# A change to a kernel

A Trainium2 kernel in Tile for eight cores. Each change is traced through the code before it is run; then its result is given, and at the end why.

## The inputs

From the reference program:

~~~python
kernel_name = 'mk_prb_d1_jaxref_r8_17d8d5'
_drawn_inputs = setup_float32
def setup_float32(seed: int=0):
    np.random.seed(seed)
    _w = jnp.asarray
    def _L0_attn_setup():
        import jax, jax.numpy as jnp
        import numpy as np
        D_MODEL = 128
        NUM_HEADS = 16
        D_HEAD = 64
        N_CTX = 256
        BATCH = 4
        NEG_INF = -10000000000.0
        key = jax.random.key(0)
        k1, k2, k3, k4, k5 = jax.random.split(key, 5)
        s = 1.0 / np.sqrt(D_MODEL).astype(np.float32)
        x = jax.random.normal(k1, (BATCH, N_CTX, D_MODEL), dtype=jnp.float32)
        W_K = jax.random.normal(k2, (NUM_HEADS, D_HEAD, D_MODEL), dtype=jnp.float32) * s
        W_Q = jax.random.normal(k3, (NUM_HEADS, D_HEAD, D_MODEL), dtype=jnp.float32) * s
        W_V = jax.random.normal(k4, (NUM_HEADS, D_HEAD, D_MODEL), dtype=jnp.float32) * s
        W_O = jax.random.normal(k5, (D_MODEL, NUM_HEADS * D_HEAD), dtype=jnp.float32) * s
        return {'x': x, 'W_K': W_K, 'W_Q': W_Q, 'W_V': W_V, 'W_O': W_O}
    _L0_attn_in = _L0_attn_setup()
    def _L0_ffn_setup():
        import jax, jax.numpy as jnp
        import numpy as np
        NUM_EXPERTS_TOTAL = 9
        TOP_K = 2
        key = jax.random.key(0)
        k0, k1, k2, k3, k4 = jax.random.split(key, 5)
        B, S, H, I = (2, 256, 128, 352)
        E = NUM_EXPERTS_TOTAL
        x = jax.random.normal(k0, (B, S, H), dtype=jnp.float32)
        Wr = jax.random.normal(k1, (H, E), dtype=jnp.float32) * 0.02
        Wg = jax.random.normal(k2, (E, H, I), dtype=jnp.float32) * 0.02
        Wu = jax.random.normal(k3, (E, H, I), dtype=jnp.float32) * 0.02
        Wd = jax.random.normal(k4, (E, I, H), dtype=jnp.float32) * 0.02
        return {'x': x, 'Wr': Wr, 'Wg': Wg, 'Wu': Wu, 'Wd': Wd}
    _L0_ffn_in = _L0_ffn_setup()
    _d = {'L0_attn_x': _L0_attn_in['x'], 'L0_attn_W_K': _L0_attn_in['W_K'], 'L0_attn_W_Q': _L0_attn_in['W_Q'], 'L0_attn_W_V': _L0_attn_in['W_V'], 'L0_attn_W_O': _L0_attn_in['W_O'], 'L0_ffn_Wr': _L0_ffn_in['Wr'], 'L0_ffn_Wg': _L0_ffn_in['Wg'], 'L0_ffn_Wu': _L0_ffn_in['Wu'], 'L0_ffn_Wd': _L0_ffn_in['Wd']}
    _x0 = _d['L0_attn_x']
    _d['L0_attn_x'] = jax.random.normal(jax.random.fold_in(jax.random.key(0), 1), (2, 1024, 128), dtype=_x0.dtype)
    del _x0
    return _d
def setup_float32(seed=0):
    import zlib
    import numpy as np
    out = dict(_drawn_inputs(seed))
    spreads = {}
    factors = {'L0_ffn_Wr': 8.0, 'L0_ffn_Wg': 8.0, 'L0_ffn_Wu': 8.0, 'L0_ffn_Wd': 8.0}
    for name, (base, spread) in spreads.items():
        noise = np.random.default_rng([zlib.crc32(name.encode()), seed]).standard_normal(out[name].shape)
        drawn = base * np.exp(spread * noise) if base else spread * noise
        out[name] = jnp.asarray(drawn.astype(out[name].dtype))
    for name, factor in factors.items():
        out[name] = (out[name] * factor).astype(out[name].dtype)
    return out
def setup_inputs():
    return {k: jnp.asarray(v).astype(jnp.bfloat16) for k, v in setup_float32(0).items()}
~~~

## The kernel

This version passes the check below.

~~~python
from concourse import bass, mybir
from concourse.libnrt import (
    PhysicalAddress,
    get_dma_mask_from_physical,
    logical_to_physical_core_id,
)
F32 = mybir.dt.float32
BF = mybir.dt.bfloat16
I32 = mybir.dt.int32
U32 = mybir.dt.uint32
AF = mybir.ActivationFunctionType
ALU = mybir.AluOpType
AX = mybir.AxisListType
ET = mybir.EngineType
CORES = 8
GROUP = 4
NE = 9
INTER = 352
N_PRE = 2
LAG = 2
SCORE_BOUND4 = 236.0
def input_shard_spec():
    heads = ("core_b", "hbm")
    return {
        "L0_attn_x": ("core_a", None, None),
        "L0_attn_W_K": (heads, None, None),
        "L0_attn_W_Q": (heads, None, None),
        "L0_attn_W_V": (heads, None, None),
        "L0_attn_W_O": (None, heads),
    }
def _engines(src, dst, want, taken):
    free = get_dma_mask_from_physical(src, dst) & ~taken
    mine = [e for e in range(16) if free >> e & 1][:want]
    assert len(mine) == want
    return sum(1 << e for e in mine)
def _chip(arm):
    rank = arm.logical % CORES
    base = arm.logical - rank
    phys = [
        logical_to_physical_core_id((base + k) % 128, arm.node_id_4, trn_type="TRN2")
        for k in range(CORES)
    ]
    assert phys[rank] == arm.pa.phys
    return rank, phys
def kernel(tc, ins, outs):
    with tc.manual_schedule(engines={ET.PE, ET.Activation, ET.DVE, ET.Pool}):
        _body(tc, ins, outs)
def _body(tc, ins, outs):
    nc = tc.nc
    x, wk, wq, wv, wo = (ins["L0_attn_" + k] for k in ("x", "W_K", "W_Q", "W_V", "W_O"))
    wr, wg, wu, wd = (ins["L0_ffn_" + k] for k in ("Wr", "Wg", "Wu", "Wd"))
    out = outs[0]
    units = [("p", e, None) for e in range(NE)] + [
        ("q", e, e + 1 if e + 1 < NE else None) for e in range(0, NE, 2)
    ]
    cw_d = nc.dram_tensor("cw_d", [NE, 256], BF)
    with (
        tc.sbuf_pool(name="cst", bufs=1) as cst,
        tc.sbuf_pool(name="wrk", bufs=3) as wrk,
        tc.sbuf_pool(name="ptp", bufs=5) as ptp,
        tc.psum_pool(name="ps_s", bufs=2) as ps_s,
        tc.psum_pool(name="ps_z", bufs=2) as ps_z,
        tc.psum_pool(name="ps_m", bufs=2) as ps_m,
        tc.collective(
            replica_groups=[list(range(CORES))],
            shared_outs=[
                (recv := cst.tile([128, GROUP, 256], BF, name="recv"))[:],
                (gath := cst.tile([128, CORES, 256], BF, name="gath"))[:],
            ],
            sems=2,
        ) as cc,
    ):
        xs = cst.tile([128, 8, 128], BF, name="xs")
        xflat = x[0]
        wqs = cst.tile([128, 2, 128], BF, name="wqs")
        wks = cst.tile([128, 2, 128], BF, name="wks")
        wvs = cst.tile([128, 2, 128], BF, name="wvs")
        wos = cst.tile([128, 256], BF, name="wos")
        def load_x(eng, h):
            eng.dma_start(
                out=xs[:, 4 * h : 4 * h + 4, :],
                in_=xflat[512 * h : 512 * h + 512, :].rearrange("(p t) d -> p t d", p=128),
            )
        def load_w(eng, s, w):
            eng.dma_start(out=s[:], in_=w.rearrange("(i j) h d -> (j h) i d", j=2))
        load_x(nc.sync, 0)
        load_w(nc.scalar, wqs, wq)
        load_w(nc.sync, wks, wk)
        load_x(nc.scalar, 1)
        load_w(nc.sync, wvs, wv)
        nc.sync.dma_start(out=wos[:], in_=wo[:, :])
        pid = nc.sync.partition_id()
        xm = cst.tile([128, 2, 128], BF, name="xm")
        nc.sync.dma_start(
            out=xm[:],
            in_=xflat[bass.ds((pid % GROUP) * 256, 256), :].rearrange("(p t) d -> p t d", p=128),
        )
        wrs = cst.tile([128, NE], BF, name="wrs")
        nc.sync.dma_start(out=wrs[:], in_=wr[:, :])
        wgs = cst.tile([128, NE, INTER], BF, name="wgs")
        nc.sync.dma_start(out=wgs[:], in_=wg.rearrange("e d i -> d e i"))
        wus = cst.tile([128, NE, INTER], BF, name="wus")
        nc.sync.dma_start(out=wus[:], in_=wu.rearrange("e d i -> d e i"))
        wds = cst.tile([128, NE, 3, 128], BF, name="wds")
        nc.sync.dma_start(
            out=wds[:, :, 0:2, :], in_=wd[:, 0:256, :].rearrange("e (p c) h -> p e c h", c=2)
        )
        nc.sync.dma_start(
            out=wds[0:96, :, 2, :], in_=wd[:, 256:352, :].rearrange("e p h -> p e h")
        )
        nc.scalar.preload_act_table_set("natural_log_exp_and_others")
        wtile = cst.tile([128, 512], BF, name="wtile")
        nc.vector.memset(wtile[:], 0.0)
        cwp = cst.tile([128, 2, 128], BF, name="cwp")
        nc.vector.memset(cwp[:], 0.0)
        ident = cst.tile([128, 128], BF, name="ident")
        nc.gpsimd.memset(ident[:], 1.0)
        nc.gpsimd.affine_select(
            out=ident[:], in_=ident[:], pattern=[[1, 128]], compare_op=ALU.is_equal,
            fill=0.0, base=0, channel_multiplier=-1,
        )
        eps = cst.tile([128, 1], F32, name="eps")
        nc.gpsimd.memset(eps[:], 1e-5)
        ones_b = cst.tile([128, 128], BF, name="ones_b")
        nc.gpsimd.memset(ones_b[:], 1.0 / 128.0)
        ones_f = cst.tile([128, 1], F32, name="ones_f")
        nc.gpsimd.memset(ones_f[:], 1.0)
        vaug = cst.tile([128, 8, 4, 65], BF, name="vaug")
        nc.gpsimd.memset(vaug[:, :, :, 64:65], 1.0)
        iota9 = cst.tile([128, NE], F32, name="iota9")
        nc.gpsimd.iota(iota9[:], pattern=[[1, NE]], base=0, channel_multiplier=0,
                       allow_small_or_imprecise_dtypes=True)
        def warm(n, size=512):
            wp = ps_z.tile([128, 512], F32, name="z")
            for _ in range(n):
                nc.tensor.matmul(wp[:, 0:size], lhsT=wtile[:, 0:128], rhs=wtile[:, 0:size], start=True, stop=True)
        wqkT = cst.tile([128, 2, 2, 128], BF, name="wqkT")
        wvoT = cst.tile([128, 2, 2, 128], BF, name="wvoT")
        wvT, woT = wvoT[:, 0], wvoT[:, 1]
        xnT = cst.tile([128, 1024], BF, name="xnT")
        st = cst.tile([128, 10, 6], F32, name="st")
        mv = cst.tile([128, 10, 2], F32, name="mv")
        rstd = cst.tile([128, 10], F32, name="rstd")
        xn = cst.tile([128, 8, 128], BF, name="xn")
        QT = cst.tile([128, 2, 1024], BF, name="QT")
        KT = cst.tile([128, 2, 1024], BF, name="KT")
        def stats(src, k0, k1, base):
            for t in range(k0, k1):
                nc.vector.bn_stats(st[:, t, :], src[:, t - base, :])
        def aggr(k0, k1):
            for t in range(k0, k1):
                nc.vector.bn_aggr(mv[:, t, :], st[:, t, :])
        def inv_std(k0, k1):
            nc.scalar.activation(rstd[:, k0:k1], mv[:, k0:k1, 1], AF.Ln, bias=eps[:])
            nc.scalar.activation(rstd[:, k0:k1], rstd[:, k0:k1], AF.Exp, scale=-0.5)
        def normed(eng, dst, src, k):
            eng.tensor_scalar(
                out=dst, in0=src, scalar1=mv[:, k, 0:1], scalar2=rstd[:, k : k + 1],
                op0=ALU.subtract, op1=ALU.mult,
            )
        def project(h, i, qk, eng):
            cols = slice(512 * h, 512 * h + 512)
            pp = ps_m.tile([128, 512], F32, name="m")
            nc.tensor.matmul(pp[:], lhsT=wqkT[:, qk, i, :], rhs=xnT[:, cols], start=True, stop=True)
            dst = (QT, KT)[qk]
            copy(eng, dst[:, i, cols], pp[:])
        def copy(eng, dst, src):
            if eng is nc.scalar:
                eng.copy(dst, src)
            else:
                eng.tensor_copy(dst, src)
        def values(kb, eng):
            pp = ps_m.tile([128, 2, 256], F32, name="m")
            for u in range(2):
                nc.tensor.matmul(
                    pp[:, u, :], lhsT=xnT[:, 128 * (kb + u) : 128 * (kb + u) + 128],
                    rhs=wvT.rearrange("p a b -> p (a b)"), start=True, stop=True,
                )
            copy(eng, vaug[:, kb : kb + 2, :, 0:64], pp[:].rearrange("p u (h d) -> p u h d", d=64))
        warm(4)
        pw = ps_m.tile([128, 2, 2, 128], F32, name="m")
        for k, w in enumerate((wqs, wks)):
            for i in range(2):
                nc.tensor.matmul(pw[:, k, i, :], lhsT=w[:, i, :], rhs=ident[:], start=True, stop=True)
            if k == 0:
                warm(2, 128)
        mm = ps_s.tile([128, 2, 512], F32, name="s")
        for i in range(2):
            for j in range(2):
                r = slice(64 * j, 64 * j + 64)
                nc.tensor.matmul(mm[:, j, 128 * i : 128 * i + 128], lhsT=wqs[r, i, :], rhs=wks[r, i, :],
                                 start=True, stop=True)
        stats(xs, 0, 4, 0)
        aggr(0, 4)
        inv_std(0, 4)
        nc.scalar.copy(wqkT[:], pw[:])
        mb = cst.tile([128, 2, 256], BF, name="mb")
        nc.scalar.copy(mb[:], mm[:, :, 0:256])
        stats(xs, 4, 7, 0)
        warm(2)
        warm(1, 256)
        normed(nc.gpsimd, xn[:, 3, :], xs[:, 3, :], 3)
        for t in range(3):
            normed(nc.vector, xn[:, t, :], xs[:, t, :], t)
        stats(xs, 7, 8, 0)
        aggr(4, 8)
        pts = [ps_z.tile([128, 256], F32, name="z") for _ in range(2)]
        for t in range(4):
            for u in range(2):
                nc.tensor.matmul(pts[u][:].rearrange("d (p t) -> d t p", t=4)[:, t, :], lhsT=xn[:, t, :],
                                 rhs=ident[:, 64 * u : 64 * u + 64], start=True, stop=True)
        nc.scalar.copy(xnT[:, 0:256], pts[0][:])
        nc.vector.tensor_copy(xnT[:, 256:512], pts[1][:])
        inv_std(4, 8)
        for t in range(4, 8):
            normed(nc.gpsimd, xn[:, t, :], xs[:, t, :], t)
        stats(xm, 8, 10, 8)
        aggr(8, 10)
        project(0, 0, 0, nc.vector)
        project(0, 0, 1, nc.scalar)
        warm(2)
        zn = cst.tile([128, 8, 256], BF, name="zn")
        zT = cst.tile([128, 2, 1024], BF, name="zT")
        op = cst.tile([128, GROUP, 2, 128], BF, name="op")
        def project_a(c):
            pt = ps_m.tile([128, 2, 256], BF, name="m")
            for u in range(2):
                for i in range(2):
                    nc.tensor.transpose(pt[:, i, 128 * u : 128 * u + 128],
                                        zn[:, 2 * c + u, 128 * i : 128 * i + 128], ident[:])
            nc.vector.tensor_copy(zT[:, :, 256 * c : 256 * c + 256], pt[:])
        def project_b(c):
            po = ps_m.tile([128, 2, 128], F32, name="m")
            for t in range(2):
                for i in range(2):
                    nc.tensor.matmul(
                        po[:, t, :],
                        lhsT=zT[:, i, 256 * c : 256 * c + 256].rearrange("h (p t) -> h t p", t=2)[:, t, :],
                        rhs=woT[:, i, :], start=i == 0, stop=i == 1,
                    )
            nc.vector.tensor_copy(op[:, c, :, :], po[:])
        def scores(qg, hp, kb):
            q0 = max(512 * qg, 128 * kb)
            n = 512 * qg + 512 - q0
            sp = ps_s.tile([128, 2, 512], F32, name="s")
            for j in range(2):
                r = slice(64 * j, 64 * j + 64)
                nc.tensor.matmul(sp[:, j, 0:n], lhsT=KT[r, hp, 128 * kb : 128 * kb + 128],
                                 rhs=QT[r, hp, q0 : q0 + n], start=True, stop=True)
            pt = ptp.tile([128, 2, 512], BF, name="pt")
            nc.scalar.activation(pt[:, :, 0:n], sp[:, :, 0:n], AF.Exp, scale=0.125)
            if 128 * kb >= 512 * qg:
                nc.gpsimd.affine_select(
                    out=pt[:, :, 0:128], in_=pt[:, :, 0:128], pattern=[[0, 2], [1, 128]],
                    compare_op=ALU.is_ge, fill=0.0, base=0, channel_multiplier=-1,
                )
            return pt, q0
        zps = {}
        def weigh(qg, hp, kb, pt, q0):
            if kb == 0:
                zps[qg, hp] = [ps_z.tile([128, 2, 2, 65], F32, name="z") for _ in range(2)]
            zp = zps[qg, hp]
            for qt in range(q0 // 128, 4 * qg + 4):
                w = qt - 4 * qg
                for j in range(2):
                    nc.tensor.matmul(
                        zp[w // 2][:, w % 2, j, :],
                        lhsT=pt[:, j, 128 * qt - q0 : 128 * qt - q0 + 128],
                        rhs=vaug[:, kb, 2 * hp + j, :],
                        start=kb == 0 and w % 2 == 0 and j == 0,
                        stop=kb == qt and w % 2 == 1 and j == 1,
                        skip_group_check=True,
                    )
            if kb >= 4 * qg and kb % 2:
                v = kb % 4 // 2
                rs = wrk.tile([128, 2, 2, 1], F32, name="rs")
                nc.vector.reciprocal(rs[:], zp[v][:, :, :, 64:65])
                qt = 4 * qg + 2 * v
                nc.vector.tensor_tensor(
                    out=zn[:, qt : qt + 2, 128 * hp : 128 * hp + 128].rearrange("p a (j d) -> p a j d", d=64),
                    in0=zp[v][:, :, :, 0:64],
                    in1=rs[:].to_broadcast([128, 2, 2, 64]),
                    op=ALU.mult,
                )
        okf = cst.tile([1, 4], F32, name="okf")
        oki = cst.tile([1, 1], I32, name="oki")
        g4 = cst.tile([128, 4], F32, name="g4")
        junk = cst.tile([128, 128], BF, name="junk")
        def bound0():
            gg = ps_m.tile([128, 512], F32, name="m")
            for k in range(4):
                m_h = mb[:, k % 2, 128 * (k // 2) : 128 * (k // 2) + 128]
                nc.tensor.matmul(gg[:, 128 * k : 128 * k + 128], lhsT=m_h, rhs=m_h, start=True, stop=True)
            for k in range(4):
                nc.scalar.activation(junk[:], gg[:, 128 * k : 128 * k + 128], AF.Square, accum_out=g4[:, k : k + 1])
        def weights_vo():
            pv = ps_m.tile([128, 2, 2, 128], F32, name="m")
            for i in range(2):
                nc.tensor.matmul(pv[:, 0, i, :], lhsT=wvs[:, i, :], rhs=ident[:], start=True, stop=True)
            for i in range(2):
                nc.tensor.matmul(pv[:, 1, i, :], lhsT=wos[:, 128 * i : 128 * i + 128], rhs=ident[:],
                                 start=True, stop=True)
            nc.vector.tensor_copy(wvoT[:], pv[:])
        def bound():
            g1 = ps_m.tile([128, 512], F32, name="m")
            nc.tensor.matmul(g1[0:1, 0:4], lhsT=ones_f[:], rhs=g4[:], start=True, stop=True)
            nc.vector.tensor_scalar(out=okf[:], in0=g1[0:1, 0:4], scalar1=SCORE_BOUND4, scalar2=None, op0=ALU.is_le)
            nc.vector.tensor_reduce(out=oki[:], in_=okf[:], axis=AX.X, op=ALU.min)
        def second_half():
            pt = ps_m.tile([128, 512], F32, name="m")
            for t in range(4):
                nc.tensor.matmul(pt[:].rearrange("d (p t) -> d t p", t=4)[:, t, :], lhsT=xn[:, 4 + t, :], rhs=ident[:],
                             start=True, stop=True)
            nc.vector.tensor_copy(xnT[:, 512:1024], pt[:])
        xmT = cst.tile([128, 2, 128], F32, name="xmT")
        wrc = cst.tile([128, NE], F32, name="wrc")
        lg = cst.tile([128, 2, NE], F32, name="lg")
        mx = cst.tile([128, 2, 8], F32, name="mx")
        ix = cst.tile([128, 2, 8], U32, name="ix")
        ixf = cst.tile([128, 2, 2], F32, name="ixf")
        dl = cst.tile([128, 2, 1], F32, name="dl")
        w2 = cst.tile([128, 2, 2], F32, name="w2")
        ex = cst.tile([128, 2, 1], F32, name="ex")
        den = cst.tile([128, 2, 1], F32, name="den")
        cw = cst.tile([128, 2, NE], F32, name="cw")
        c2 = cst.tile([128, 2, NE], F32, name="c2")
        xnm = cst.tile([128, 2, 128], BF, name="xnm")
        xmn = cst.tile([128, 256], BF, name="xmn")
        cwT = cst.tile([128, 256], BF, name="cwT")
        cwb = cst.tile([128, NE, 256], BF, name="cwb")
        xe = cst.tile([128, NE, 256], BF, name="xe")
        def route0():
            pt = ps_m.tile([128, 2, 128], BF, name="m")
            for t in range(2):
                nc.tensor.transpose(pt[:, t, :], xm[:, t, :], ident[:])
            nc.vector.tensor_copy(xmT[:], pt[:])
            mu = ps_m.tile([128, NE], F32, name="m")
            nc.tensor.matmul(mu[:], lhsT=ones_b[:], rhs=wrs[:], start=True, stop=True)
            nc.vector.tensor_tensor(out=wrc[:], in0=wrs[:], in1=mu[:], op=ALU.subtract)
        def route1b():
            for t in range(2):
                normed(nc.vector, xnm[:, t, :], xm[:, t, :], 8 + t)
        def route1():
            lp = ps_m.tile([128, 2, NE], F32, name="m")
            for t in range(2):
                nc.tensor.matmul(lp[:, t, :], lhsT=xmT[:, t, :], rhs=wrc[:], start=True, stop=True)
            nc.vector.tensor_copy(lg[:], lp[:])
        def route2():
            for t in range(2):
                nc.vector.max(mx[:, t, :], lg[:, t, :])
            for t in range(2):
                nc.vector.max_index(ix[:, t, :], mx[:, t, :], lg[:, t, :])
            nc.vector.tensor_sub(dl[:], mx[:, :, 1:2], mx[:, :, 0:1])
            nc.vector.tensor_copy(ixf[:], ix[:, :, 0:2])
            nc.vector.tensor_mul(dl[:], dl[:], rstd[:, 8:10].rearrange("p (t o) -> p t o", o=1))
            nc.scalar.activation(ex[:], dl[:], AF.Exp)
        def route2b():
            nc.vector.tensor_scalar(out=den[:], in0=ex[:], scalar1=1.0, scalar2=None, op0=ALU.add)
            nc.vector.reciprocal(w2[:, :, 0:1], den[:])
            nc.vector.tensor_mul(w2[:, :, 1:2], ex[:], w2[:, :, 0:1])
            for t in range(2):
                for k, dst in ((0, cw), (1, c2)):
                    nc.gpsimd.tensor_scalar(out=dst[:, t, :], in0=iota9[:], scalar1=ixf[:, t, k : k + 1],
                                            scalar2=w2[:, t, k : k + 1], op0=ALU.is_equal, op1=ALU.mult)
            nc.gpsimd.tensor_add(cwp[:, :, 0:NE], cw[:], c2[:])
        def route3():
            pt = ps_m.tile([128, 2, 128], BF, name="m")
            for t in range(2):
                nc.tensor.transpose(pt[:, t, :], xnm[:, t, :], ident[:])
            nc.vector.tensor_copy(xmn[:], pt[:].rearrange("p a b -> p (a b)"))
        def route4():
            pt = ps_m.tile([128, 2, 128], BF, name="m")
            for t in range(2):
                nc.tensor.transpose(pt[:, t, :], cwp[:, t, :], ident[:])
            nc.vector.tensor_copy(cwT[0:NE, :], pt[0:NE].rearrange("p a b -> p (a b)"))
            nc.sync.dma_start(out=cw_d[:, :], in_=cwT[0:NE, :])
            nc.sync.dma_start(
                out=cwb[:], in_=cw_d[:, :].rearrange("(o e) t -> o e t", o=1).to_broadcast([128, NE, 256])
            )
        def gated(e0, e1):
            nc.gpsimd.tensor_tensor(
                out=xe[:, e0:e1, :], in0=cwb[:, e0:e1, :],
                in1=xmn[:].rearrange("p (o t) -> p o t", o=1).to_broadcast([128, e1 - e0, 256]), op=ALU.mult,
            )
        def cols(w, e, c):
            if c == 2:
                return w[:, e, 256:352]
            return w[:, e, 0:256].rearrange("d (p c) -> d c p", c=2)[:, c, :]
        def members(unit):
            kind, a, b = unit
            if kind == "p":
                return 128, [(a, 0), (a, 1)]
            return 96, [(a, 2)] + ([(b, 2)] if b is not None else [])
        def first(dst, unit, w, rhs):
            rows, mem = members(unit)
            for k, (e, c) in enumerate(mem):
                nc.tensor.matmul(dst[0:rows, 256 * k : 256 * k + 256], lhsT=cols(w, e, c), rhs=rhs(e),
                                 start=True, stop=True)
            return rows, 256 * len(mem)
        up = {}
        def upward(n_u):
            rows, mem = members(units[n_u])
            pu = ps_m.tile([128, 512], F32, name="m")
            _, n = first(pu, units[n_u], wus, lambda e: xmn[:])
            us = cst.tile([128, 512], BF, name="us%d" % n_u)
            e0, e1 = mem[0][0], mem[-1][0]
            if e0 == e1 and len(mem) == 2:
                g = cwb[0:rows, e0 : e0 + 1, :].to_broadcast([rows, 2, 256])
            else:
                g = cwb[0:rows, e0 : e1 + 1, :]
            nc.vector.tensor_tensor(
                out=us[0:rows, 0:n].rearrange("p (k t) -> p k t", t=256),
                in0=pu[0:rows, 0:n].rearrange("p (k t) -> p k t", t=256), in1=g, op=ALU.mult,
            )
            up[n_u] = us
        S, V = nc.scalar, nc.vector
        fill = {
            0: [weights_vo, lambda: values(0, V), lambda: values(2, S)],
            1: [lambda: project(0, 1, 0, V), lambda: project(0, 1, 1, V)],
            2: [second_half, bound0],
            3: [lambda: project(1, 0, 0, V)],
            4: [route0, bound],
            5: [lambda: inv_std(8, 10), route1],
            6: [route1b],
            7: [route2],
            8: [route2b],
            9: [route3],
            10: [lambda: project(1, 0, 1, V), route4],
            11: [lambda: values(4, V)],
            12: [lambda: values(6, V)],
            13: [lambda: project(1, 1, 0, V)],
            14: [lambda: project_a(0)],
            15: [lambda: project_b(0), lambda: upward(0)],
            16: [lambda: upward(1), lambda: gated(5, 7)],
            17: [lambda: project(1, 1, 1, V), lambda: gated(7, 9)],
            18: [lambda: upward(2), lambda: project_a(1)],
            19: [lambda: upward(3), lambda: project_b(1)],
            20: [lambda: upward(4)],
            21: [lambda: upward(9)],
            22: [lambda: upward(10)],
            23: [lambda: upward(11)],
        }
        steps = [(qg, hp, kb) for qg in range(2) for hp in range(2) for kb in range(4 * qg + 4)]
        live = []
        for k, s in enumerate(steps):
            live.append(s + scores(*s))
            for f in fill.get(k, []):
                f()
            if len(live) > LAG:
                weigh(*live.pop(0))
        hid = {}
        order = [0, 1, 9, 2, 10, 3, 11, 4, 12, 5, 6, 13, 7, 8]
        flip = [0]
        def hidden(n_u):
            unit = units[n_u]
            if n_u in up:
                flip[0] ^= 1
                if flip[0]:
                    pg = ps_m.tile([128, 512], F32, name="m")
                else:
                    pg = ps_s.tile([128, 2, 512], F32, name="s")[:, 0, :]
                u_ap = up[n_u]
            else:
                pgu = ps_s.tile([128, 2, 512], F32, name="s")
                pg, u_ap = pgu[:, 0, :], pgu[:, 1, :]
            rows, n = first(pg, unit, wgs, lambda e: xmn[:])
            if n_u not in up:
                first(u_ap, unit, wus, lambda e: xe[:, e, :])
            gs = wrk.tile([128, 512], BF, name="gs")
            nc.scalar.activation(gs[0:rows, 0:n], pg[0:rows, 0:n], AF.Silu)
            hid[n_u] = rows, n, gs, u_ap
        def mult(n_u):
            rows, n, gs, u_ap = hid[n_u]
            hs = cst.tile([128, 512], BF, name="hs%d" % n_u)
            nc.vector.tensor_tensor(out=hs[0:rows, 0:n], in0=gs[0:rows, 0:n], in1=u_ap[0:rows, 0:n], op=ALU.mult)
            hid[n_u] = hs
        weigh(*live.pop(0))
        project_a(2)
        weigh(*live.pop(0))
        hidden(order[0])
        project_b(2)
        project_a(3)
        hidden(order[1])
        mult(order[0])
        project_b(3)
        mult(order[1])
        ok = nc.values_load(oki[0:1, 0:1], min_val=0, max_val=1)
        with tc.If(ok < 1):
            causal = cst.tile([128, 1920], F32, name="causal")
            nc.gpsimd.memset(causal[:], 3.0e38)
            nc.gpsimd.affine_select(
                out=causal[:], in_=causal[:], pattern=[[-1, 1920]], compare_op=ALU.is_ge,
                fill=-3.0e38, base=896, channel_multiplier=1,
            )
            with tc.For_i(0, 8, 1) as qt:
                qc = cst.tile([128, 2, 128], BF, name="qc")
                nc.vector.tensor_copy(qc[:], QT[:, :, bass.ds(qt * 128, 128)])
                for hh in range(4):
                    r = slice(64 * (hh % 2), 64 * (hh % 2) + 64)
                    sp = ps_s.tile([128, 1024], F32, name="s")
                    for k0 in range(0, 1024, 512):
                        nc.tensor.matmul(sp[:, k0 : k0 + 512], lhsT=qc[r, hh // 2, :],
                                         rhs=KT[r, hh // 2, k0 : k0 + 512], start=True, stop=True)
                    sc = cst.tile([128, 1024], F32, name="sc")
                    nc.vector.tensor_tensor(out=sc[:], in0=sp[:], in1=causal[:, bass.ds(qt * (-128) + 896, 1024)], op=ALU.min)
                    mxr = cst.tile([128, 1], F32, name="mxr")
                    nc.vector.reduce_max(mxr[:], sc[:], axis=AX.X)
                    nc.vector.tensor_scalar(out=sc[:], in0=sc[:], scalar1=mxr[:], scalar2=-3.0e38,
                                            op0=ALU.subtract, op1=ALU.max)
                    pb = cst.tile([128, 1024], BF, name="pb")
                    rsum = cst.tile([128, 1], F32, name="rsum")
                    nc.scalar.activation(pb[:], sc[:], AF.Exp, scale=0.125, accum_out=rsum[:])
                    rin = cst.tile([128, 1], F32, name="rin")
                    nc.vector.reciprocal(rin[:], rsum[:])
                    pT = cst.tile([128, 8, 128], BF, name="pT")
                    tp = ps_m.tile([128, 8, 128], BF, name="m")
                    for kb in range(8):
                        nc.tensor.transpose(tp[:, kb, :], pb[:, 128 * kb : 128 * kb + 128], ident[:])
                    nc.vector.tensor_copy(pT[:], tp[:])
                    zz = ps_z.tile([128, 64], F32, name="z")
                    for kb in range(8):
                        nc.tensor.matmul(zz[:], lhsT=pT[:, kb, :], rhs=vaug[:, kb, hh, 0:64],
                                         start=kb == 0, stop=kb == 7)
                    nc.vector.tensor_scalar(out=zn[:, bass.ds(qt, 1), 64 * hh : 64 * hh + 64],
                                            in0=zz[:].rearrange("p (o d) -> p o d", o=1), scalar1=rin[:],
                                            scalar2=None, op0=ALU.mult)
            for c in range(GROUP):
                project_a(c)
                project_b(c)
            nc.scalar.preload_act_table_set("silu_and_others")
        for arm in tc.SwitchCoreId([ET.Pool], n=512):
            rank, phys = _chip(arm)
            b = rank // GROUP
            taken, sends = 0, []
            for c in range(GROUP):
                dst = phys[GROUP * b + c]
                m = _engines(phys[rank], dst, 4, taken)
                taken |= m
                pa = PhysicalAddress.from_phys(dst)
                sends.append(bass.RemoteDMATransfer(
                    dma_engine_mask=m, srcs=[op[:, c, :, :].rearrange("p t d -> p (t d)")],
                    dsts=[bass.Dst(recv[:, rank % GROUP, :], rid=arm.pa.rid, pnc=pa.pnc, write_sem=cc.sems[0].sem)],
                ))
            cc.remote_dma_fused(sends)
        cc.wait_inc(cc.sems[0], 16, acquire=[recv[:]])
        acc = [ps_z.tile([128, 128], F32, name="z") for _ in range(2)]
        def down(n_u, stop):
            rows, mem = members(units[n_u])
            hs = hid[n_u]
            for k, (e, c) in enumerate(mem):
                for t in range(2):
                    nc.tensor.matmul(
                        acc[t][:], lhsT=hs[0:rows, 256 * k + 128 * t : 256 * k + 128 * t + 128],
                        rhs=wds[0:rows, e, c, :], start=False, stop=stop and k == len(mem) - 1,
                    )
        for t in range(2):
            nc.tensor.matmul(acc[t][:], lhsT=ident[:], rhs=xm[:, t, :], start=True, stop=False)
        for k in range(N_PRE, len(order)):
            hidden(order[k])
            if k > N_PRE:
                mult(order[k - 1])
            if k == 6:
                for src in range(GROUP):
                    for t in range(2):
                        nc.tensor.matmul(acc[t][:], lhsT=ident[:], rhs=recv[:, src, 128 * t : 128 * t + 128],
                                         start=False, stop=False)
            down(order[k - 2], False)
        mult(order[-1])
        down(order[-2], False)
        down(order[-1], True)
        res = cst.tile([128, 256], BF, name="res")
        nc.vector.tensor_copy(res[:, 0:128], acc[0][:])
        nc.scalar.copy(res[:, 128:256], acc[1][:])
        for arm in tc.SwitchCoreId([ET.Pool, ET.SP], n=512):
            rank, phys = _chip(arm)
            masks = [get_dma_mask_from_physical(p, phys[0]) for p in phys]
            pa = PhysicalAddress.from_phys(phys[0])
            cc.remote_dma(gath[:, rank, :], res[:], remote_sem=cc.sems[1], pid=pa.pnc,
                          routing_id=arm.pa.rid, dma_engine_mask=masks[rank])
            if rank == 0:
                cc.wait_inc(cc.sems[1], sum(bin(m).count("1") for m in masks), acquire=[gath[:]])
                nc.sync.dma_start(
                    out=out.rearrange("b (c p t) d -> p (b c) (t d)", c=GROUP, t=2), in_=gath[:]
                )
~~~

## The check

Each version is built for the chip and then run in the instruction-level simulator with its race detector on. The run must end, and the outputs must be finite and agree with the reference within bounds. A version can fail by a data race, a semaphore race, a deadlock, NaN or inf, wrong values, a read of memory that it has not written, or a refusal by the build. The simulator fills memory that was never written with NaN and refuses most reads of bytes that still belong to an earlier tile. Tile gives a tile its slot at its first write; tiles of one tag take their slots in the order in which the code first writes them, while other ready work may be reordered; a deadlock over slots is found when the kernel is built. The race detector takes semaphore waits and drains, with what follows from them, as order. Queue order serves between TensorE's matmuls and transposes, except in the row-tile case below; on another engine it does not order a compute instruction's write after an earlier compute instruction's read, whatever the distance. It also counts as data races, when nothing orders them, two engines on one PSUM bank and 32-partition quadrant, reads included; two matmuls from different row tiles of one tiling mode into one bank and quadrant; and two Pool instructions in which different Q7 cores both read or both write the same 16 partitions, the cores being counted from each operand's start partition. A wait on an engine's compute instruction covers its earlier compute instructions. Most reads of SBUF or PSUM bytes last written under another tensor's name are refused, padding included.

## Change 1, to the kernel above

~~~diff
--- before.py
+++ after.py
@@ -197,7 +197,14 @@
         mb = cst.tile([128, 2, 256], BF, name="mb")
         nc.scalar.copy(mb[:], mm[:, :, 0:256])
         stats(xs, 4, 7, 0)
-        warm(2)
+        pv = ps_m.tile([128, 2, 2, 128], F32, name="m")
+        for i in range(2):
+            nc.tensor.matmul(pv[:, 0, i, :], lhsT=wvs[:, i, :], rhs=ident[:], start=True, stop=True)
+        for i in range(2):
+            nc.tensor.matmul(pv[:, 1, i, :], lhsT=wos[:, 128 * i : 128 * i + 128], rhs=ident[:],
+                             start=True, stop=True)
+        nc.scalar.copy(wvoT[:], pv[:])
+        warm(1)
         warm(1, 256)
         normed(nc.gpsimd, xn[:, 3, :], xs[:, 3, :], 3)
         for t in range(3):
@@ -212,13 +219,25 @@
         nc.scalar.copy(xnT[:, 0:256], pts[0][:])
         nc.vector.tensor_copy(xnT[:, 256:512], pts[1][:])
         inv_std(4, 8)
-        for t in range(4, 8):
+        for t in range(4, 6):
             normed(nc.gpsimd, xn[:, t, :], xs[:, t, :], t)
         stats(xm, 8, 10, 8)
         aggr(8, 10)
         project(0, 0, 0, nc.vector)
         project(0, 0, 1, nc.scalar)
-        warm(2)
+        for t in range(6, 8):
+            normed(nc.vector, xn[:, t, :], xs[:, t, :], t)
+        gg = ps_z.tile([128, 512], F32, name="z")
+        for k in range(4):
+            m_h = mb[:, k % 2, 128 * (k // 2) : 128 * (k // 2) + 128]
+            nc.tensor.matmul(gg[:, 128 * k : 128 * k + 128], lhsT=m_h, rhs=m_h, start=True, stop=True)
+        g4 = cst.tile([128, 4], F32, name="g4")
+        junk = cst.tile([128, 128], BF, name="junk")
+        def square(k):
+            nc.scalar.activation(junk[:], gg[:, 128 * k : 128 * k + 128], AF.Square, accum_out=g4[:, k : k + 1])
+        inv_std(8, 10)
+        square(0)
+        warm(1)
         zn = cst.tile([128, 8, 256], BF, name="zn")
         zT = cst.tile([128, 2, 1024], BF, name="zT")
         op = cst.tile([128, GROUP, 2, 128], BF, name="op")
@@ -284,23 +303,6 @@
                 )
         okf = cst.tile([1, 4], F32, name="okf")
         oki = cst.tile([1, 1], I32, name="oki")
-        g4 = cst.tile([128, 4], F32, name="g4")
-        junk = cst.tile([128, 128], BF, name="junk")
-        def bound0():
-            gg = ps_m.tile([128, 512], F32, name="m")
-            for k in range(4):
-                m_h = mb[:, k % 2, 128 * (k // 2) : 128 * (k // 2) + 128]
-                nc.tensor.matmul(gg[:, 128 * k : 128 * k + 128], lhsT=m_h, rhs=m_h, start=True, stop=True)
-            for k in range(4):
-                nc.scalar.activation(junk[:], gg[:, 128 * k : 128 * k + 128], AF.Square, accum_out=g4[:, k : k + 1])
-        def weights_vo():
-            pv = ps_m.tile([128, 2, 2, 128], F32, name="m")
-            for i in range(2):
-                nc.tensor.matmul(pv[:, 0, i, :], lhsT=wvs[:, i, :], rhs=ident[:], start=True, stop=True)
-            for i in range(2):
-                nc.tensor.matmul(pv[:, 1, i, :], lhsT=wos[:, 128 * i : 128 * i + 128], rhs=ident[:],
-                                 start=True, stop=True)
-            nc.vector.tensor_copy(wvoT[:], pv[:])
         def bound():
             g1 = ps_m.tile([128, 512], F32, name="m")
             nc.tensor.matmul(g1[0:1, 0:4], lhsT=ones_f[:], rhs=g4[:], start=True, stop=True)
@@ -330,13 +332,12 @@
         cwb = cst.tile([128, NE, 256], BF, name="cwb")
         xe = cst.tile([128, NE, 256], BF, name="xe")
         def route0():
-            pt = ps_m.tile([128, 2, 128], BF, name="m")
-            for t in range(2):
-                nc.tensor.transpose(pt[:, t, :], xm[:, t, :], ident[:])
-            nc.vector.tensor_copy(xmT[:], pt[:])
-            mu = ps_m.tile([128, NE], F32, name="m")
-            nc.tensor.matmul(mu[:], lhsT=ones_b[:], rhs=wrs[:], start=True, stop=True)
-            nc.vector.tensor_tensor(out=wrc[:], in0=wrs[:], in1=mu[:], op=ALU.subtract)
+            pt = ps_m.tile([128, 3, 128], F32, name="m")
+            for t in range(2):
+                nc.tensor.matmul(pt[:, t, :], lhsT=xm[:, t, :], rhs=ident[:], start=True, stop=True)
+            nc.tensor.matmul(pt[:, 2, 0:NE], lhsT=ones_b[:], rhs=wrs[:], start=True, stop=True)
+            nc.vector.tensor_copy(xmT[:], pt[:, 0:2, :])
+            nc.vector.tensor_tensor(out=wrc[:], in0=wrs[:], in1=pt[:, 2, 0:NE], op=ALU.subtract)
         def route1b():
             for t in range(2):
                 normed(nc.vector, xnm[:, t, :], xm[:, t, :], 8 + t)
@@ -415,41 +416,38 @@
             up[n_u] = us
         S, V = nc.scalar, nc.vector
         fill = {
-            0: [weights_vo, lambda: values(0, V), lambda: values(2, S)],
-            1: [lambda: project(0, 1, 0, V), lambda: project(0, 1, 1, V)],
-            2: [second_half, bound0],
-            3: [lambda: project(1, 0, 0, V)],
-            4: [route0, bound],
-            5: [lambda: inv_std(8, 10), route1],
-            6: [route1b],
-            7: [route2],
-            8: [route2b],
-            9: [route3],
-            10: [lambda: project(1, 0, 1, V), route4],
-            11: [lambda: values(4, V)],
-            12: [lambda: values(6, V)],
-            13: [lambda: project(1, 1, 0, V)],
-            14: [lambda: project_a(0)],
-            15: [lambda: project_b(0), lambda: upward(0)],
-            16: [lambda: upward(1), lambda: gated(5, 7)],
-            17: [lambda: project(1, 1, 1, V), lambda: gated(7, 9)],
-            18: [lambda: upward(2), lambda: project_a(1)],
-            19: [lambda: upward(3), lambda: project_b(1)],
-            20: [lambda: upward(4)],
-            21: [lambda: upward(9)],
-            22: [lambda: upward(10)],
-            23: [lambda: upward(11)],
+            0: [lambda: square(1), lambda: square(2), lambda: values(0, V), second_half],
+            1: [lambda: square(3), lambda: values(2, S), lambda: project(1, 0, 0, V)],
+            2: [route0],
+            3: [route1],
+            4: [route2, lambda: project(1, 0, 1, V)],
+            5: [route2b, lambda: values(4, V)],
+            6: [route1b, lambda: values(6, V)],
+            7: [route4],
+            8: [route3, bound],
+            9: [lambda: project(0, 1, 0, V)],
+            10: [lambda: project(0, 1, 1, S)],
+            12: [lambda: project(1, 1, 0, V), lambda: gated(1, 2)],
+            13: [lambda: upward(9)],
+            14: [lambda: project(1, 1, 1, V), lambda: gated(2, 3)],
+            15: [lambda: upward(10)],
+            16: [lambda: project_a(0), lambda: gated(3, 5)],
+            17: [lambda: project_b(0), lambda: gated(5, 7)],
+            18: [lambda: project_a(1), lambda: upward(11), lambda: gated(7, 9)],
+            19: [lambda: project_b(1), lambda: upward(12)],
+            20: [lambda: upward(13)],
+            21: [lambda: upward(0)],
         }
-        steps = [(qg, hp, kb) for qg in range(2) for hp in range(2) for kb in range(4 * qg + 4)]
+        steps = [(qg, hp, kb) for hp in range(2) for qg in range(2) for kb in range(4 * qg + 4)]
         live = []
         for k, s in enumerate(steps):
             live.append(s + scores(*s))
-            for f in fill.get(k, []):
+            for f in fill.get(k - 1, []):
                 f()
             if len(live) > LAG:
                 weigh(*live.pop(0))
         hid = {}
-        order = [0, 1, 9, 2, 10, 3, 11, 4, 12, 5, 6, 13, 7, 8]
+        order = [0, 9, 1, 10, 2, 11, 3, 12, 4, 13, 5, 6, 7, 8]
         flip = [0]
         def hidden(n_u):
             unit = units[n_u]
@@ -474,16 +472,17 @@
             hs = cst.tile([128, 512], BF, name="hs%d" % n_u)
             nc.vector.tensor_tensor(out=hs[0:rows, 0:n], in0=gs[0:rows, 0:n], in1=u_ap[0:rows, 0:n], op=ALU.mult)
             hid[n_u] = hs
+        hidden(order[0])
         weigh(*live.pop(0))
+        weigh(*live.pop(0))
+        hidden(order[1])
         project_a(2)
-        weigh(*live.pop(0))
-        hidden(order[0])
+        project_a(3)
         project_b(2)
-        project_a(3)
-        hidden(order[1])
         mult(order[0])
         project_b(3)
         mult(order[1])
+        warm(2)
         ok = nc.values_load(oki[0:1, 0:1], min_val=0, max_val=1)
         with tc.If(ok < 1):
             causal = cst.tile([128, 1920], F32, name="causal")
~~~

### Trace

1. Hunks in order.
 - Prologue: `warm(2)` gives way to a `pv` tile (ps_m), four matmuls and `nc.scalar.copy(wvoT[:], pv[:])`, then `warm(1)`.
 - Second half: `xn` blocks 6 and 7 move to VectorE. `gg` moves to ps_z, `square(k)` is a new helper, `inv_std(8, 10)` and `square(0)` run early, and `warm(1)` replaces `warm(2)`.
 - `bound0` and `weights_vo` are removed, and `g4` and `junk` are declared earlier.
 - `route0`: one F32 `[128, 3, 128]` ps_m tile replaces a BF tile plus `mu`.
 - `fill` is rewritten and read with `k - 1`. `steps` puts `hp` outside `qg`. `order` changes.
 - Tail: `hidden(order[0])` comes before the last two weighs, both `project_a` calls come before `project_b(2)`, and `warm(2)` is added.

2. Prologue `pv`. It is `[128,2,2,128]` F32, 2048 bytes, one bank. ps_m order is `pw`, `pv`, then the two project tiles. The first `pp` needs the slot of `pw`, read by `nc.scalar.copy(wqkT[:], pw[:])`; the second needs that of `pv`, read by the new copy. Both copies are queued on ScalarE before the project copies, so no cycle forms. Could four `start=True` writes in one bank destroy each other? By the Trainium skill's PSUM page, the flag clears bits and not data, and none of the four accumulates. `wvs` and `wos` are loaded by DMA before use. ScalarE reads PSUM and writes bf16 to SBUF, which is legal.

3. ps_z slots. `pts[0]` and `pts[1]` hold both slots. `gg` takes the first after `nc.scalar.copy(xnT[:, 0:256], pts[0][:])`, and `warm(1)` takes the other. At k=2 the first `weigh` writes two z tiles, and one needs the slot of `gg`. Is the last reader of `gg` queued before that `weigh`? The loop uses `fill.get(k - 1, [])`: k=1 runs `square(1)` and `square(2)`, and k=2 runs `square(3)` before `weigh(*live.pop(0))`. ScalarE at k=2 has the exp of step 2, `square(3)`, then the copy of `values(2, S)`. None of them needs the matmuls of that weigh. The suspicion of a slot deadlock closes on `1: [lambda: square(3), ...`.

4. `square` data. `gg` reads `mb`, written by `nc.scalar.copy(mb[:], mm[:, :, 0:256])`. Column k of `g4` is written by `square(k)`, the last at k=2. `bound` is in entry 8 and runs at k=9, so all four columns are written. `junk` is rewritten by ScalarE with Tile's tracking, and nothing reads it. No later line rebinds `gg`.

5. Normalisation. `inv_std(8, 10)` reads `mv[:, 8:10, 1]`, written by `aggr(8, 10)` just before. VectorE norms of blocks 6 and 7 read `xs`, `mv` and `rstd`, all from partition 0, so the two-quadrant hazard does not arise. `stats(xs, 7, 8, 0)` and `aggr(4, 8)` precede them. `second_half` at k=1 reads blocks 4..7, all produced before it.

6. `route0`. `pt` is 3*128*4 = 1536 bytes, inside a bank. The matmuls have bf16 operands and F32 output. The third writes `pt[:, 2, 0:NE]`, and VectorE reads only `pt[:, 0:2, :]` and `pt[:, 2, 0:NE]`, so no unwritten byte is read. Could VectorE's copy of blocks 0..1 collide with the third matmul in the same bank? The matmul comes before the copy in the code, and Tile serializes same-bank pairs of two engines within a tensor. The subtraction has one PSUM input, which is allowed.

7. Steps by hand. k=0..3 is (qg0,hp0), k=4..11 is (qg1,hp0), k=12..15 is (qg0,hp1), k=16..23 is (qg1,hp1). `weigh` at k handles step k-2. Entry n runs at k=n+1, after `scores(k)`.
 - Q hp0 second half: entry 1, k=2; needed k=4.
 - K hp0 second half: entry 4, k=5; needed at kb=4, k=8.
 - Hp1 first halves: entries 9 and 10, k=10 and 11; needed k=12.
 - Q hp1 second half: entry 12, k=13; needed k=16.
 - K hp1 second half: entry 14, k=15; needed k=20.
 - `values(0)`: k=1, weighed k=2. `values(2)`: k=2, weighed k=4. `values(4)`: k=6, weighed k=10. `values(6)`: k=7, weighed k=12.
 The tightest is `project(0, 1, 1, S)` at k=11 against k=12, and it holds.

8. `zn`. `project_a(0)` needs query blocks 0 and 1 for both hp. Step 13 (kb=1, hp1) writes them at the end of k=15, and `project_a(0)` runs at k=17. Blocks 2 and 3 come from step 15 at the end of k=17, and `project_a(1)` runs at k=19. The tail weighs steps 22 and 23 before `project_a(2)` and `project_a(3)`, so blocks 4..7 exist. Each `project_b` follows its `project_a`. Each (qg, hp) group still ends before the next group's kb=0 weigh, so two z slots suffice.

9. Routing: `route0` k=3, `route1` k=4, `route2` k=5, `route2b` k=6, `route1b` k=7, `route4` k=8, `route3` k=9. `route2` reads `rstd[:, 8:10]`, ready. `route4` reads `cwp`, ready. `route3` reads `xnm` from `route1b`. The first reader of `xmn` and `cwb` is `gated(1, 2)` at k=13, after both. Its slice has one expert and a broadcast shape `[128, 1, 256]`, a plain size-one dimension.

10. Who writes `xe`? `up` becomes {9, 10, 11, 12, 13, 0}, so `hidden` reads `xe` for units 1..8. The gated ranges are 1, 2, 3..4, 5..6 and 7..8, which cover them. Expert 0 of `xe` is unwritten, but unit 0 is in `up`. The highest entry is 21, run at k=22, so no fill is lost. Unit 13 has one member: n=256 and `g` is `cwb[0:96, 8:9, :]`, matching shapes. There are six `us` tiles where eight stood, so SBUF use falls.

11. ps_s in the final loop, bufs=2. `flip` sends 0, 10 and 12 to ps_m and 9, 11 and 13 to ps_s. After unit 9 the ps_s users are 1, 2, 11, 3, 4, 13, 5, 6, 7, 8. Unit 11 (k=5) needs unit 1's slot; `mult(order[2])` was issued at k=3. Unit 3 (k=6) needs unit 2's, whose mult is at k=5. Unit 4 (k=8) needs 11's, Silu done at k=5. Unit 13 (k=9) needs 3's, mult at k=7. Unit 5 (k=10) needs 4's, mult at k=9. Unit 6 (k=11) needs 13's, Silu. Unit 7 (k=12) needs 5's, mult at k=11. Unit 8 (k=13) needs 6's, mult at k=12. Every release is issued before the need.

12. `down`. k=2 uses order[0] and k=3 uses order[1], both multiplied in the tail. k=4 uses order[2], multiplied at k=3. At most three `gs` are live. `order` names each of 0..13 once.

13. Tail. `hidden(order[0])` reads `up[0]`, set at k=22, and its ps_m tile is freed by Silu. All exps of the step loop have been issued by then. `warm(2)` takes a z slot whose reader is an already issued VectorE multiply, and its tile is dead before the If and `acc`. The collective lines keep their form: `op` is complete after `project_b(3)`.

14. Weighing. No fault followed. The riskiest new access is `gg` in ps_z held across the start of the step loop; it closes because `square(3)` runs at k=2 before the first `weigh`. Next is the reordered hp1 projection, closed at k=11 before k=12. The forecast is a pass, with some doubt left for builder details.

Verdict before the run: it passes the check (chance of passing: 90 in 100).

### Result

The version passed the check.

## Why change 1 passed

A near version deadlocked:

~~~text
concourse.bass_interp.DeadlockException: Deadlock detected!
Tile z_323 (needed by I-328, InstMatmult from kernel.py::285) is waiting for a slot of tag 'z' (without tag= or offset=, a tile's tag is its name) of pool 'ps_z' (bufs=2); all of that tag's slots are held by z_251, z_322.
If the tiles on a line above must be live at the same time, raise bufs= for their tag or give some of them another tag.
Core 0, ins I-329, InstMatmult from kernel.py::285 deadlocked waiting for instruction I-328, InstMatmult from kernel.py::285 to start in instruction I-329
[cut]
~~~

From that version to this one:

~~~diff
--- before.py
+++ after.py
@@ -417,7 +417,7 @@
         S, V = nc.scalar, nc.vector
         fill = {
-            0: [lambda: square(1), lambda: values(0, V), second_half],
-            1: [lambda: square(2), lambda: values(2, S), lambda: project(1, 0, 0, V)],
-            2: [lambda: square(3), route0],
+            0: [lambda: square(1), lambda: square(2), lambda: values(0, V), second_half],
+            1: [lambda: square(3), lambda: values(2, S), lambda: project(1, 0, 0, V)],
+            2: [route0],
             3: [route1],
             4: [route2, lambda: project(1, 0, 1, V)],
~~~

The easiest place to break was the ps_z pool, which has `bufs=2`. `gg` sits in one slot from the prologue on, and its last reader is `square(3)`. The first `weigh`, at k=2, first-writes two z tiles, so the second needs the slot of `gg`.

The line that keeps this right is `1: [lambda: square(3), lambda: values(2, S), ...`. Read through `fill.get(k - 1, [])`, it runs at k=2, before `weigh(*live.pop(0))`. Ahead of `square(3)` on ScalarE are only instructions whose matmuls were issued before that weigh, so the slot comes free.

The near version had `2: [lambda: square(3), route0]`, which runs at k=3. ScalarE then meets the exp of `scores` for k=3 before `square(3)`. The score matmuls for that exp stand on TensorE behind the first weigh, and that weigh waits for the slot. The cycle is closed.

The message says that z_323 waits while z_251 and z_322 hold both slots. It names no kernel variables: z_251 is likely `gg`, and z_322 and z_323 the two tiles of the first weigh. The rule, from the message and the stated slot rule, is that a slot is not given out again while a reader of its tile is outstanding, and that the build finds the deadlock.

On a chip. No chip run of this version is shown, and a pass in the simulator leaves that open.

The trace in hindsight. The forecast was right. Step 3 decided it: it placed `square(3)` at k=2, ahead of the first `weigh`, and checked that nothing before it on ScalarE depends on that weigh. The result settles for the simulator the doubt about builder details in step 14. It also agrees with the same-bank ordering in step 6, the projection deadlines in step 7 and the ps_s rotation in step 11.

To carry over. When a PSUM tile made in a prologue is read by pieces spread over a software-pipelined loop, find the trip that next needs its slot, and check that the last read is issued before it, with nothing ahead of that read on its engine that depends on the waiting matmuls. Include any index shift such as `k - 1`.
